# A change to a kernel

A Trainium2 kernel in raw Bass. Each change is traced through the code before it is run; then its result is given, and at the end why.

## The inputs

From the reference program:

~~~python
kernel_name = 'mk_seq_preln_d1_jaxref_r8_38cda3'
_drawn_inputs = setup_inputs
def setup_inputs(seed: int=0):
    np.random.seed(seed)
    _w = jnp.asarray
    def _L0_attn_setup():
        import jax, jax.numpy as jnp
        import numpy as np
        HEADS, D_MODEL, D_V = (16, 128, 64)
        D_K = D_MODEL // HEADS
        key = jax.random.key(seed)
        k1, k2, k3, k4, k5 = jax.random.split(key, 5)
        B, T = (2, 256)
        s = 1.0 / np.sqrt(D_MODEL)
        return {'x': jax.random.normal(k1, (B, T, D_MODEL), dtype=jnp.float32), 'Wq': jax.random.normal(k2, (D_MODEL, HEADS * D_K), dtype=jnp.float32) * s, 'Wk': jax.random.normal(k3, (D_MODEL, HEADS * D_K), dtype=jnp.float32) * s, 'Wv': jax.random.normal(k4, (D_MODEL, HEADS * D_V), dtype=jnp.float32) * s, 'Wo': jax.random.normal(k5, (HEADS * D_V, D_MODEL), dtype=jnp.float32) * (1.0 / np.sqrt(HEADS * D_V))}
    _L0_attn_in = _L0_attn_setup()
    def _L0_ffn_setup():
        import jax, jax.numpy as jnp
        import numpy as np
        NUM_EXPERTS = 8
        EXPERT_CAPACITY = 2.0
        key = jax.random.key(seed)
        k1, k2, k3, k4 = jax.random.split(key, 4)
        B, T, C, H, E = (4, 512, 128, 512, NUM_EXPERTS)
        x = jax.random.normal(k1, (B, T, C), jnp.float32)
        gate_w = jax.random.normal(k2, (C, E), jnp.float32) * 0.02
        w1 = jax.random.normal(k3, (E, C, H), jnp.float32) * 0.02
        w2 = jax.random.normal(k4, (E, H, C), jnp.float32) * 0.02
        return {'x': x, 'gate_w': gate_w, 'w1': w1, 'w2': w2}
    _L0_ffn_in = _L0_ffn_setup()
    _d = {'L0_attn_x': _L0_attn_in['x'], 'L0_attn_Wq': _L0_attn_in['Wq'], 'L0_attn_Wk': _L0_attn_in['Wk'], 'L0_attn_Wv': _L0_attn_in['Wv'], 'L0_attn_Wo': _L0_attn_in['Wo'], 'L0_ffn_gate_w': _L0_ffn_in['gate_w'], 'L0_ffn_w1': _L0_ffn_in['w1'], 'L0_ffn_w2': _L0_ffn_in['w2']}
    _x0 = _d['L0_attn_x']
    _d['L0_attn_x'] = jax.random.normal(jax.random.fold_in(jax.random.key(seed), 1), (16, 256, 128), dtype=_x0.dtype)
    del _x0
    return _d
def setup_inputs(seed=0):
    import zlib
    import numpy as np
    out = dict(_drawn_inputs(seed))
    spreads = {}
    factors = {'L0_ffn_gate_w': 5.358, 'L0_ffn_w1': 4.79, 'L0_ffn_w2': 4.711}
    for name, (base, spread) in spreads.items():
        noise = np.random.default_rng([zlib.crc32(name.encode()), seed]).standard_normal(out[name].shape)
        drawn = base * np.exp(spread * noise) if base else spread * noise
        out[name] = jnp.asarray(drawn.astype(out[name].dtype))
    for name, factor in factors.items():
        out[name] = (out[name] * factor).astype(out[name].dtype)
    return out
~~~

## The kernel

This version passes the check below. Parts that the changes do not touch are left out, as marked.

~~~python
import numpy as np
import concourse.bass as bass
from concourse import mybir
from contextlib import ExitStack
F32 = mybir.dt.float32
F32R = mybir.dt.float32r
BF16 = mybir.dt.bfloat16
U32 = mybir.dt.uint32
ALU = mybir.AluOpType
ACT = mybir.ActivationFunctionType
AX = mybir.AxisListType
P = 128
B, T, D = 16, 256, 128
TB = T // P
H, DK, DV = 16, 8, 64
HG = 4
G = H // HG
ROWS = P // HG
HALF = P // 2
UNITS = B * G
# ... lines 21 to 25 left out
RING = 2
# ... lines 27 to 47 left out
def bcast(ap, axis, n):
# ... lines 49 to 51 left out
    return ap.broadcast_to(shape)
def f32(ap):
    return ap.bitcast(F32)
def block_kernel(nc, x, w_q, w_k, w_v, w_o, gate_w, w1, w2, out):
    x_tiles = x.rearrange("b (t p) d -> p (b t) d", p=P)
    out_tiles = out.rearrange("b (t p) d -> p (b t) d", p=P)
    with ExitStack() as ctx:
# ... lines 59 to 62 left out
        def sem(name):
            return ctx.enter_context(nc.semaphore(name))
# ... lines 65 to 71 left out
        eps_sb = sb("eps_sb", [P, TB])
# ... lines 73 to 106 left out
        with ExitStack() as early:
            def sa(name, shape, dt=F32):
                return sb(name, shape, dt, early)
            k_diag_even = sa("k_diag_even", [P, G, HG, T], F32R)
            k_diag = [k_diag_even, sa("k_diag_odd", [P, G, HG, T], F32R)]
            qT = [sa(f"qT{r}", [P, G, T], F32R) for r in range(RING)]
# ... lines 113 to 148 left out
        toks = [sb(f"toks{r}", [P, LB, E * CAP], BF16) for r in range(RING)]
        assert nc.sbuf_base == early_end
        q_rows = nc.dram_tensor("q_rows", [H, 4, DK, T], F32).ap()
        k_rows = nc.dram_tensor("k_rows", [H, 4, DK, T], F32).ap()
        tok_rows = nc.dram_tensor("tok_rows", [P, CAP], BF16).ap()
        s0_ps = ps("s0_ps", [P, HG, P])
        s1_ps = ps("s1_ps", [P, HG, T])
        t_ps = [ps(f"t_ps{r}", [P, 512]) for r in range(RING)]
        ctx_ps = ps("ctx_ps", [P, 2, T])
        misc_ps = [ps(f"misc_ps{r}", [P, 512]) for r in range(RING)]
        pick_ps = [misc_ps[0][:, :].rearrange("p (e s) -> p e s", e=E),
                   s0_ps[:, :, :].rearrange("p i (a s) -> p (i a) s", a=2)]
        h_ps = [s1_ps[:, 2 * r:2 * r + 2, :] for r in range(RING)]
        y_ps = t_ps[1][:, :].rearrange("p (q d) -> p q d", q=QB)
        side_ps = t_ps[0]
        out_ps = ctx_ps[:, :, :].rearrange("p t (a d) -> p t a d", a=2)
        last_out_ps = [to.rearrange("p (t a d) -> p t a d", t=TB, a=2)
                       for to in (misc_ps[0][:, :], s0_ps[:, :, :].rearrange("p i q -> p (i q)"),
                                  t_ps[0][:, :], misc_ps[1][:, :])]
        last_place = [half for part in (xin_hi[0], xin_lo[0]) for half in
                      (part[:, 0:EP, :, :].rearrange("p e q s -> p e (q s)"),
                       part[:, EP:E, :, :].rearrange("p e q s -> p e (q s)"))]
        own_w_hi, own_w_lo = [k_diag[1][:, 0, k, :].rearrange("p (w c) -> p w c", w=2) for k in range(2)]
        own_hi = k_diag[1][:, 0, 2:4, :]
        own_ps = misc_ps[1][:, :].rearrange("p (w t) -> p w t", w=2)
        def w2_of(e):
            return w2_first[:, e, :, :] if e < EP else w2_rest[:, e - EP, :, :]
        def out_ps_of(b):
            return out_ps if b < LAST else last_out_ps[b - LAST]
        def place_of(b):
            return place[b % RING][:, :, :] if b < LAST else last_place[b - LAST]
        XPARTS = (0, 1, 4, 8, 12, 16)
        x_loaded = [sem(f"x_loaded{i}") for i in range(len(XPARTS) - 1)]
        wqk_loaded = sem("wqk_loaded")
        wv_loaded = sem("wv_loaded")
        wo_loaded = sem("wo_loaded")
        consts = sem("consts")
        consts2 = sem("consts2")
        zeroed = sem("zeroed")
        halves = sem("halves")
        w_hi = sem("w_hi")
        w_lo = sem("w_lo")
        bn1_done = sem("bn1_done")
        stats1 = sem("stats1")
        var1_done = sem("var1_done")
        rstd1_done = sem("rstd1_done")
        xn1_ready = sem("xn1_ready")
        xT_done = sem("xT_done")
        xT_hi_done = sem("xT_hi_done")
        xT_ready = sem("xT_ready")
        qk_done = sem("qk_done")
        qk_hi_done = sem("qk_hi_done")
        qk_lo_done = sem("qk_lo_done")
        qk_stored = sem("qk_stored")
        zeroed_own = sem("zeroed_own")
        signs = sem("signs")
        own_w = sem("own_w")
        own_done = sem("own_done")
        own_hi_done = sem("own_hi_done")
        own_ready = sem("own_ready")
        qk_loaded = sem("qk_loaded")
        v_done = sem("v_done")
        v_ready = sem("v_ready")
        s0_done = sem("s0_done")
        s1_done = sem("s1_done")
        max0 = sem("max0")
        max1 = sem("max1")
        exp0 = sem("exp0")
        exp1 = sem("exp1")
        filled0 = sem("filled0")
        inv0 = sem("inv0")
        inv1 = sem("inv1")
        normed = sem("normed")
        t_done = sem("t_done")
        t_act = sem("t_act")
        t_dve = sem("t_dve")
        ctx_done = sem("ctx_done")
# ... lines 226 to 280 left out
                batch(b, b % 2)
            with engine.Fori(2, STATIC // 2) as pair:
                for k in range(2):
                    batch(pair * 2 + k, k)
            for b in range(STATIC, B):
                batch(b, b % 2)
        def at(u, units):
            return isinstance(u, int) and u in units
        block = ctx.enter_context(nc.Block())
        @block.sync
        def _(sp):
            def load_x(i):
                part = slice(XPARTS[i] * TB, XPARTS[i + 1] * TB)
                sp.dma_start(x_all[:, part, :], x_tiles[:, part, :]).then_inc(x_loaded[i], 16)
            def load_rows(b, groups, loaded, heads=range(HG)):
                sp.dma_start(f32(qT[b % RING][:, groups, :]),
                             q_rows.rearrange("(j i) r d t -> (i r d) j t", j=G)[:, groups, :]).then_inc(loaded, 16)
                for i in heads:
                    sp.dma_start(f32(k_diag[b % RING][i * ROWS:(i + 1) * ROWS, groups, i, :]),
                                 k_rows.rearrange("(j i) r d t -> i (r d) j t", j=G)[i][:, groups, :]).then_inc(loaded, 16)
            w2_parts = w2.rearrange("e (k p) c -> p e k c", p=P)
            load_x(0)
            sp.dma_start(wv_raw[:, :], w_v).then_inc(wv_loaded, 16)
            load_x(1)
            sp.dma_start(wo_sb[:, :, :], w_o.rearrange("(c p) n -> p c n", p=P)).then_inc(wo_loaded, 16)
            sp.dma_start(gate_sb[:, :], gate_w).then_inc(wo_loaded, 16)
            for b in range(B):
                sp.wait_ge(qk_hi_done, b + 1)
                await_count(sp, qk_loaded, QK_LOADS * b)
                store_rows(sp, qk_hi, Q_HI)
                if b > 0:
                    store_rows(sp, qk_hi, K_HI)
                sp.wait_ge(qk_lo_done, b + 1)
                store_rows(sp, qk_lo, Q_LO)
                if b > 0:
                    store_rows(sp, qk_lo, K_LO)
                sp.wait_ge(qk_stored, QK_STORES * (b + 1))
                if b < RING:
                    sp.wait_ge(zeroed, 3 + 4 * b)
                await_count(sp, s1_done, G * (b - 1))
                if b == 0:
                    load_rows(b, slice(1, G), qk_loaded, range(2))
                else:
                    load_rows(b, slice(0, G), qk_loaded)
                if b == 1:
                    for i in range(2, len(XPARTS) - 1):
                        load_x(i)
                if b == 4:
                    sp.dma_start(w1_raw[:, :, :], w1.rearrange("e c h -> c e h")).then_inc(w1_loaded, 16)
                if b == 6:
                    sp.dma_start(w2_first[:, :, :, :], w2_parts[:, 0:EP, :, :]).then_inc(w2_loaded, 16)
            rows = tok_rows.rearrange("(b e) s -> b (e s)", e=E)
            def store_toks(p):
                part = slice(p * HALF, (p + 1) * HALF)
                sp.wait_ge(row_ready[p], 1)
                sp.dma_start(tok_rows[part, :], tok_row[:, :]).then_inc(row_stored, 16)
                sp.wait_ge(row_stored, 16 * (p + 1))
            def load_toks(i):
                await_count(sp, pick_ready, (i - 1) * LB)
                if i < RING:
                    sp.wait_ge(qk_done, B)
                    sp.wait_ge(xT_done, B)
                    sp.wait_ge(w_lo, 3)
                sp.dma_start(toks[i % RING][:, :, :],
                             bcast(rows[i * LB:(i + 1) * LB, :], 0, P)).then_inc(toks_loaded[i], 16)
            store_toks(0)
            load_toks(0)
            load_toks(1)
            sp.wait_ge(ctx_done, UNITS - G)
            sp.dma_start(w2_rest[:, :, :, :], w2_parts[:, EP:E, :, :]).then_inc(w2_loaded, 16)
            for i in range(RING, LOADS // 2):
                load_toks(i)
            store_toks(1)
            for i in range(LOADS // 2, LOADS):
                load_toks(i)
            with sp.Fori(0, B) as b:
                sp.wait_ge(out_ready, b + 1)
                sp.dma_start(out_tiles[:, bass.ds(b * TB, TB), :], x_all[:, bass.ds(b * TB, TB), :]).then_inc(stored, 16)
            sp.wait_ge(stored, 16 * B)
        @block.gpsimd
        def _(pool):
# ... lines 362 to 365 left out
            nc.gpsimd.memset(eps_sb[:, :], EPS).then_inc(consts, 1)
# ... lines 367 to 384 left out
            def half_products():
# ... lines 386 to 394 left out
                for at in (HALF - 1, P - 1):
                    nc.gpsimd.affine_select(out=half_masks[:, 1, :], in_=half_masks[:, 1, :], compare_op=ALU.not_equal,
                                            fill=MASKED, base=-at, pattern=[[0, HALF]], channel_multiplier=1).then_inc(halves, 1)
                    nc.gpsimd.affine_select(out=half_rows[:, 1, lower], in_=half_rows[:, 1, lower], compare_op=ALU.not_equal,
                                            fill=1.0, base=-at, pattern=[[0, HALF]], channel_multiplier=1).then_inc(halves, 1)
                    nc.gpsimd.affine_select(out=half_rows[:, 1, upper], in_=half_rows[:, 1, upper], compare_op=ALU.not_equal,
                                            fill=0.0, base=-at, pattern=[[0, HALF]], channel_multiplier=1).then_inc(halves, 1)
                    pool.wait_ge(halves, 7 if at < HALF else 10)
            def norm1_scale(b):
                pool.wait_ge(stats1, b + 1)
                nc.gpsimd.tensor_tensor(var1[:, :], mv1[:, :, 1], eps_sb[:, :], ALU.add).then_inc(var1_done, 1)
                pool.wait_ge(var1_done, b + 1)
                nc.gpsimd.tensor_tensor(rstd1[:, :], var1[:, :], neg_half[:, :], ALU.pow).then_inc(rstd1_done, 1)
            def norm_scale(b):
                pool.wait_ge(stats2, b + 1)
                nc.gpsimd.tensor_tensor(var2[:, :], mv2[:, :, 1], eps_sb[:, :], ALU.add).then_inc(var2_done, 1)
                pool.wait_ge(var2_done, b + 1)
                nc.gpsimd.tensor_tensor(rstd2[:, :], var2[:, :], neg_half[:, :], ALU.pow).then_inc(rstd2_done, 1)
            def split_w1(e):
                pool.wait_ge(w1_hi_done, e // 2 + 1)
                nc.gpsimd.tensor_tensor(w1_lo[:, e, :], w1_raw[:, e, :], f32(w1_hi[:, e, :]),
                                        ALU.subtract).then_inc(w1_ready, 1)
            def batch(b, par):
                for j in range(G):
                    u, r = b * G + j, j % RING
                    if j == 1 and has(b + 2, B):
                        norm1_scale(b + 2)
                    if j == 0 and has(b - 2, B):
                        norm_scale(b - 2)
                    if has(u, UNITS):
                        pool.wait_ge(inv0, u + 1)
                        await_count(pool, t_done, (u - 1) * 3)
                        nc.gpsimd.tensor_tensor(
                            probn[r][:, 0:HG * P].rearrange("p (i k) -> p i k", i=HG),
                            prob[r][:, 0:HG * P].rearrange("p (i k) -> p i k", i=HG),
                            bcast(inv[:, r, 0, :], 2, P), ALU.mult).then_inc(normed, 1)
                    if has(u, UNITS):
                        pool.wait_ge(inv1, u + 1)
                        nc.gpsimd.tensor_tensor(
                            probn[r][:, HG * P:].rearrange("p (i k) -> p i k", i=HG),
                            prob[r][:, HG * P:].rearrange("p (i k) -> p i k", i=HG),
                            bcast(inv[:, r, 1, :], 2, T), ALU.mult).then_inc(normed, 1)
                    if at(u, SPLIT_UNITS):
                        split_w1(u - SPLIT_UNITS[0])
            mask_shapes()
            norm1_scale(0)
# ... lines 441 to 446 stand in the diff
                           allow_small_or_imprecise_dtypes=True).then_inc(numbered, 1)
            batches(pool, batch)
            for e in range(len(SPLIT_UNITS), 4):
                split_w1(e)
            norm_scale(B - 2)
            for e in range(4, E):
                split_w1(e)
            norm_scale(B - 1)
            for m in range(B):
                parts = y_parts[m // QB % RING]
                pool.wait_ge(y_hi_ready, m + 1)
                nc.gpsimd.tensor_tensor(parts[:, :, m % EP, 1, :], y_sb[m % RING][:, :, :],
                                        f32(parts[:, :, m % EP, 0, :]), ALU.subtract).then_inc(y_lo_ready, 1)
        @block.scalar
        def _(act):
            act.dma_start(wqk_raw[:, 0, :], w_q).then_inc(wqk_loaded, 16)
            act.dma_start(wqk_raw[:, 1, :], w_k).then_inc(wqk_loaded, 16)
            act.wait_ge(wqk_loaded, 32)
            for w in range(2):
                nc.scalar.activation(wqk_hi[:, w, :], wqk_raw[:, w, :], ACT.Copy,
                                     scale=(DK ** -0.5 if w == 0 else 1.0)).then_inc(w_hi, 1)
            def zero_keys(r, j, done):
                act.wait_ge(consts, 4)
                nc.scalar.activation(k_diag[r][:, j, :, :].rearrange("p i t -> p (i t)"),
                                     eps_sb[:, 0:1].broadcast_to([P, HG * T]), ACT.Copy, scale=0.0).then_inc(done, 1)
            def repeat_weights():
                act.wait_ge(w_hi, 2)
                for w in range(2):
                    nc.scalar.activation(own_w_hi[:, w, :].rearrange("p (i r d) -> p i r d", i=HG, r=4),
                                         bcast(f32(wqk_hi[:, w, 0:HG * DK]).rearrange("p (i d) -> p i d", i=HG), 2, 4),
                                         ACT.Copy).then_inc(own_w, 1)
            def split_norms(b, par, source=misc_ps[0]):
                act.wait_ge(xT_done, b + 1)
                nc.scalar.activation(xT_hi[par][:, :], source[:, 0:T], ACT.Copy).then_inc(xT_hi_done, 1)
            def split_qk(b):
                act.wait_ge(qk_done, b + 1)
                await_count(act, qk_stored, QK_STORES * b)
                nc.scalar.activation(qk_hi[:, :, :], misc_ps[0][:, :].rearrange("p (a t) -> p a t", a=2),
                                     ACT.Copy).then_inc(qk_hi_done, 1)
            def copy_values(w, q, vb, source=misc_ps[0]):
                act.wait_ge(v_done, w + 1)
                await_count(act, ctx_done, w - q - G)
                nc.scalar.activation(v_sb[vb][:, q % 2, (q // 2) * 512:(q // 2 + 1) * 512],
                                     source[:, :], ACT.Copy).then_inc(v_ready, 1)
# ... lines 491 to 505 left out
                nc.scalar.activation(xg_hi[:, bass.ds(b * TB, TB), :], xn2[:, :, :], ACT.Copy).then_inc(xg_hi_done, 1)
            def split_w1(ep):
                pair = slice(2 * ep, 2 * ep + 2)
                if ep == 0:
                    act.wait_ge(w1_loaded, 16)
                    act.wait_ge(s1_done, UNITS - G)
                    act.wait_ge(s0_done, UNITS - G)
                nc.scalar.activation(w1_hi[:, pair, :], w1_raw[:, pair, :], ACT.Copy).then_inc(w1_hi_done, 1)
            def weights(p):
                act.wait_ge(route[p], 2)
                nc.scalar.activation(shifted[:, :, :], shifted[:, :, :], ACT.Exp).then_inc(weight_done[p], 1)
            def copy_xin(b):
                act.wait_ge(pick_done, b + 1)
                if b == 0:
                    act.wait_ge(s1_done, UNITS)
                    act.wait_ge(s0_done, UNITS)
                await_count(act, h_done, (b // QB - 1) * 16)
                nc.scalar.activation(xin_hi[b // QB % RING][:, :, b % QB, :], pick_ps[b % RING],
                                     ACT.Copy).then_inc(xin_hi_ready, 1)
            def gelu(n, k):
                act.wait_ge(h_done, 4 * n + k + 1)
                nc.scalar.activation(hT[n % RING][:, k // 2, 2 * (k % 2):2 * (k % 2) + 2, :],
                                     h_ps[k % 2], ACT.Gelu).then_inc(h_ready, 1)
            def split_y(m):
                act.wait_ge(y_ready, m + 1)
                if m == 0:
                    act.wait_ge(ctx_done, UNITS)
                    act.wait_ge(t_done, 3 * UNITS)
                await_count(act, out_done, (m // QB - 1) * QB)
                nc.scalar.activation(y_parts[m // QB % RING][:, :, m % EP, 0, :], y_sb[m % RING][:, :, :],
                                     ACT.Copy).then_inc(y_hi_ready, 1)
            def batch(b, par):
                for j in range(G):
                    u = b * G + j
                    r1, r2, rm = (j + 1) % RING, j % RING, (j + 1) % RING
                    if has(u + 1, UNITS):
# ... lines 542 to 549 stand in the diff
                        split_qk(b + 2)
                    if has(u - 1, UNITS):
                        copy_turned(u - 1, rm)
                    if at(u, (63,)):
                        copy_xin(0)
                    if has(u + 1, UNITS):
                        act.wait_ge(max1, u + 2)
                        exps(r1, 1, s1_ps, T, HG * P, exp1)
                    if has(u - 1, UNITS):
                        copy_turned_late(u - 1, rm)
                    if at(u, (63,)):
                        copy_xin(1)
                    if has(u + 2, UNITS):
                        copy_values(u + 2, (j + 2) % G, par if j < 2 else 1 - par)
                    if j == 1 and has(b - 2, B):
                        copy_xg(b - 2)
                    if at(u, (41,)):
                        weights(0)
                    if at(u, W1_UNITS):
                        split_w1(u - W1_UNITS[0])
            repeat_weights()
            split_norms(0, 0)
            zero_keys(0, 0, zeroed_own)
            act.wait_ge(wv_loaded, 16)
            nc.scalar.activation(wv_hi[:, :], wv_raw[:, :], ACT.Copy).then_inc(w_hi, 1)
            split_qk(0)
            act.wait_ge(qk_hi_done, 1)
            store_rows(act, qk_hi, K_HI)
            act.wait_ge(qk_lo_done, 1)
            store_rows(act, qk_lo, K_LO)
            zero_keys(0, 3, zeroed)
            split_norms(1, 1, misc_ps[1])
            act.wait_ge(max0, 1)
            exps(0, 0, s0_ps, P, 0, exp0)
            act.wait_ge(qk_stored, QK_STORES)
            act.wait_ge(zeroed, 3)
            for i in range(2, HG):
                act.dma_start(f32(k_diag[0][i * ROWS:(i + 1) * ROWS, 1:G, i, :]),
                              k_rows.rearrange("(j i) r d t -> i (r d) j t", j=G)[i][:, 1:G, :]).then_inc(qk_loaded, 16)
# ... lines 589 to 594 stand in the diff
            copy_xin(2)
            copy_turned_late(63, 1)
            copy_xin(3)
            nc.scalar.activation(holds_gelu[:, :], eps_sb[:, 0:1], ACT.Gelu)
            copy_xg(B - 2)
            for ep in range(len(W1_UNITS), EP):
                split_w1(ep)
            for n in range(B + 2):
                for b in GATHERED_AT.get(n, ()):
                    copy_xin(b)
                m = n - 2
                if n < B:
                    if n == 0:
                        act.wait_ge(v_done, UNITS)
                    if n == 1:
                        act.wait_ge(wo_done, UNITS)
                        act.wait_ge(qk_stored, QK_STORES * B)
                    await_count(act, y_done, n - 1)
                    for k in range(4):
                        if k == 2 and has(m, B):
                            split_y(m)
                        gelu(n, k)
                        if k == 1:
                            for b in GATHERED_AMID.get(n, ()):
                                copy_xin(b)
                        if n == 0 and k == 3:
                            copy_xin(4)
                        if n == 1 and k == 3:
                            copy_xg(B - 1)
                        if n == 2 and k == 3:
                            weights(1)
                            nc.scalar.activation(holds_gelu[:, :], eps_sb[:, 0:1], ACT.Gelu)
                    for b in GATHERED_AFTER.get(n, ()):
                        copy_xin(b)
                elif has(m, B):
                    split_y(m)
        @block.vector
        def _(dve):
# ... lines 633 to 642 left out
            def norm(dst, src, mv, rstd, done):
                for tb in range(TB):
                    last = nc.vector.tensor_scalar(dst[:, tb, :], src(tb), mv[:, tb, 0:1], rstd[:, tb:tb + 1],
                                                   ALU.subtract, ALU.mult)
                last.then_inc(done, 1)
            def split_qk_weights():
                dve.wait_ge(w_hi, 2)
                nc.vector.scalar_tensor_tensor(out=wqk_lo[:, 0, :], in0=wqk_raw[:, 0, :], scalar=DK ** -0.5,
                                               in1=f32(wqk_hi[:, 0, :]), op0=ALU.mult, op1=ALU.subtract).then_inc(w_lo, 1)
                nc.vector.tensor_tensor(wqk_lo[:, 1, :], wqk_raw[:, 1, :], f32(wqk_hi[:, 1, :]),
                                        ALU.subtract).then_inc(w_lo, 1)
            def sign_copies():
                dve.wait_ge(consts2, 1)
                for w, low in enumerate((ident[:, :].rearrange("p (a l c) -> p a l c", a=HG, l=2)[:, :, 1, :],
                                         ident[:, :].rearrange("p (a l c) -> p a l c", a=2 * HG, l=2)[:, :, 1, :])):
                    nc.vector.tensor_reduce(out=is_low[:, w:w + 1], in_=low, axis=AX.XY, op=ALU.add).then_inc(signs, 1)
                dve.wait_ge(signs, 2)
                nc.vector.tensor_scalar(hi_sign[:, :], is_low[:, :], -2.0, 1.0, ALU.mult, ALU.add).then_inc(signs, 1)
            def repeat_weights():
                dve.wait_ge(w_lo, 2)
                for w in range(2):
                    nc.vector.tensor_copy(own_w_lo[:, w, :].rearrange("p (i r d) -> p i r d", i=HG, r=4),
                                          bcast(wqk_lo[:, w, 0:HG * DK].rearrange("p (i d) -> p i d", i=HG), 2, 4)
                                          ).then_inc(own_w, 1)
            def split_own():
                dve.wait_ge(own_done, 1)
                dve.wait_ge(signs, 3)
                for w in range(2):
                    nc.vector.tensor_scalar(own_hi[:, w, :], own_ps[:, w, :], hi_sign[:, w:w + 1], None,
                                            ALU.mult).then_inc(own_hi_done, 1)
                dve.wait_ge(own_hi_done, 2)
                dve.wait_ge(zeroed_own, 1)
                nc.vector.scalar_tensor_tensor(out=qT[0][:, 0, :], in0=own_ps[:, 0, :], scalar=is_low[:, 0:1],
                                               in1=f32(own_hi[:, 0, :]), op0=ALU.mult, op1=ALU.add)
                for i in range(HG):
                    rows = slice(i * ROWS, (i + 1) * ROWS)
                    last = nc.vector.scalar_tensor_tensor(out=k_diag[0][rows, 0, i, :], in0=own_ps[rows, 1, :],
                                                          scalar=is_low[rows, 1:2], in1=f32(own_hi[rows, 1, :]),
                                                          op0=ALU.mult, op1=ALU.add)
                last.then_inc(own_ready, 1)
            def zero_keys(r, j):
                dve.wait_ge(consts, 4)
                nc.vector.tensor_scalar(k_diag[r][:, j, :, :].rearrange("p i t -> p (i t)"),
                                        eps_sb[:, 0:1].broadcast_to([P, HG * T]), 0.0, None, ALU.mult).then_inc(zeroed, 1)
            def norm1(b):
                dve.wait_ge(rstd1_done, b + 1)
                await_count(dve, xT_done, b)
                norm(xn1, lambda tb: x_all[:, b * TB + tb, :], mv1, rstd1, xn1_ready)
            def split_norms(b, par, source=misc_ps[0]):
                dve.wait_ge(xT_hi_done, b + 1)
                nc.vector.tensor_tensor(xT_lo[par][:, :], source[:, 0:T], f32(xT_hi[par][:, :]),
                                        ALU.subtract).then_inc(xT_ready, 1)
            def split_qk(b):
                dve.wait_ge(qk_hi_done, b + 1)
                nc.vector.tensor_tensor(qk_lo[:, :, :], misc_ps[0][:, :].rearrange("p (a t) -> p a t", a=2),
                                        f32(qk_hi[:, :, :]), ALU.subtract).then_inc(qk_lo_done, 1)
            def add_x(b):
                tiles = bass.ds(b * TB, TB)
                dve.wait_ge(wo_done, (b + 1) * G)
                nc.vector.tensor_tensor(x_all[:, tiles, :], misc_ps[1][:, 0:T].rearrange("p (t d) -> p t d", t=TB),
                                        x_all[:, tiles, :], ALU.add).then_inc(x1_ready, 1)
            def norm2_stats(b):
                dve.wait_ge(x1_ready, b + 1)
                await_count(dve, rstd2_done, b)
                norm_stats(lambda tb: x_all[:, b * TB + tb, :], bn6b, mv2, bn2_done, b + 1, stats2)
            def norm2(b):
                dve.wait_ge(rstd2_done, b + 1)
                await_count(dve, x2T_done, b)
                await_count(dve, xg_lo_done, b)
                norm(xn2, lambda tb: x_all[:, b * TB + tb, :], mv2, rstd2, xn2_ready)
            def copy_gate(b, source):
                dve.wait_ge(gate_done, b + 1)
                nc.vector.tensor_copy(gate_logit[:, bass.ds(b * TB, TB), :],
                                      source[:, 0:TB * E].rearrange("p (t e) -> p t e", t=TB)).then_inc(gate_ready, 1)
            def copy_x2T(b, source):
                dve.wait_ge(x2T_done, b + 1)
                await_count(dve, gate_done, b)
                nc.vector.tensor_copy(xn2T[:, :], source[:, 0:T]).then_inc(x2T_ready, 1)
            def split_xg(b):
                dve.wait_ge(xg_hi_done, b + 1)
                tiles = bass.ds(b * TB, TB)
                nc.vector.tensor_tensor(xg_lo[:, tiles, :], xn2[:, :, :], f32(xg_hi[:, tiles, :]),
# ... lines 725 to 741 left out
            def softmax(p):
# ... lines 743 to 749 left out
                for tb in range(TB):
                    last = nc.vector.tensor_tensor(
                        probs[:, tb, :, :], shifted[:, :, :].rearrange("p (b t) e -> p t b e", t=TB)[:, tb, :, :],
                        bcast(inv_total[:, :].rearrange("p (b t) -> p t b", t=TB)[:, tb, :], 2, E), ALU.mult)
# ... lines 754 to 829 left out
            def scale_y(m):
# ... lines 831 to 836 left out
                nc.vector.tensor_tensor(y_sb[m % RING][:, :, :], y_ps, bcast(chances, 2, D), ALU.mult).then_inc(y_ready, 1)
            def batch(b, par):
                for j in range(G):
                    u = b * G + j
# ... lines 841 to 852 left out
                    if j == 0 and has(b - 3, B):
                        if at(u, (44,)):
                            dve.wait_ge(probsT_done[0], 1)
                        copy_gate(b - 3, misc_ps[0])
                        if at(u, (44,)):
# ... lines 858 to 873 left out
                    if j == 3 and has(b + 2, B):
                        split_qk(b + 2)
# ... lines 876 to 879 left out
                    if at(u, (63,)):
# ... lines 881 to 887 left out
                    if at(u, (40,)):
                        shift_logits(0)
                    if at(u, (42,)):
                        softmax(0)
                    if at(u, TOP_UNITS):
                        for s in TOP_UNITS[u]:
                            top_round(0, s)
                    if at(u, (60,)):
                        tops(0)
                    if at(u, (61,)):
                        picks(0)
                    if at(u, (62,)):
                        picks(1)
                    if at(u, (63,)):
                        split_xin(0)
                        picks(3)
                        split_xin(1)
                    if has(u + 1, UNITS):
                        dve.wait_ge(exp1, u + 2)
                        nc.vector.reciprocal(inv[:, r1, 1, :], sums[:, r1, 1, :]).then_inc(inv1, 1)
            sign_copies()
            dve.wait_ge(x_loaded[0], 16)
            norm_stats(lambda tb: x_all[:, tb, :], bn6, mv1, bn1_done, 1, stats1)
            norm1(0)
            split_qk_weights()
            repeat_weights()
            split_norms(0, 0)
            dve.wait_ge(x_loaded[1], 16)
            norm_stats(lambda tb: x_all[:, TB + tb, :], bn6, mv1, bn1_done, 2, stats1)
            zero_keys(0, 1)
            zero_keys(0, 2)
            split_qk(0)
            split_own()
            norm1(1)
            dve.wait_ge(s0_done, 1)
            nc.vector.tensor_reduce(out=neg_max[:, 0, 0, :], in_=s0_ps[:, :, :], axis=AX.X, op=ALU.max, negate=True).then_inc(max0, 1)
            dve.wait_ge(w_hi, 3)
            nc.vector.tensor_tensor(wv_lo[:, :], wv_raw[:, :], f32(wv_hi[:, :]), ALU.subtract).then_inc(w_lo, 1)
            split_norms(1, 1, misc_ps[1])
            dve.wait_ge(s1_done, 1)
            nc.vector.tensor_reduce(out=neg_max[:, 0, 1, :], in_=s1_ps[:, :, :], axis=AX.X, op=ALU.max, negate=True).then_inc(max1, 1)
# ... lines 929 to 941 stand in the diff
            copy_turned(63, 1)
            picks(4)
            split_xin(3)
            copy_context(63, 1)
            picks(5)
            norm2(B - 2)
            dve.wait_ge(twiceT_done[0], 1)
            copy_gate(B - 3, side_ps)
            slots(0)
            split_xg(B - 2)
            copy_x2T(B - 2, side_ps)
            add_x(B - 1)
            norm2_stats(B - 1)
            split_xin(4)
            norm2(B - 1)
            for n in range(B + 2):
                for b in GATHERED_AT.get(n, ()):
                    take_gathered(b)
                if n == 1:
                    copy_gate(B - 2, side_ps)
                    split_xg(B - 1)
                if n == 2:
                    copy_gate(B - 1, side_ps)
                    shift_logits(1)
                if n == 7:
                    slots(1)
                for b in GATHERED_AMID.get(n, ()):
                    split_xin(b)
                    picks(b + 2)
                if n == 3:
                    softmax(1)
                for s in TOPS_AHEAD.get(n, ()):
                    top_round(1, s)
                if n == 5:
                    tops(1)
# ... lines 977 to 1006 left out
        def _(pe):
# ... lines 1008 to 1023 left out
            def queries_keys(xb):
                for w in range(2):
                    last = split_product(misc_ps[0][:, w * T:(w + 1) * T], wqk_hi[:, w, :], wqk_lo[:, w, :],
                                         xT_hi[xb][:, :], xT_lo[xb][:, :])
                last.then_inc(qk_done, 1)
# ... lines 1029 to 1033 left out
            def first_scores(q, kb):
                nc.tensor.matmul(s0_ps[:, :, :], qT[kb][:, q, 0:P], k_diag[kb][:, q, :, 0:P], start=False, stop=True,
                                 skip_group_check=True).then_inc(s0_done, 1)
            def second_scores(q, kb):
# ... lines 1038 to 1044 left out
                for rows, i in tiles:
                    last = nc.tensor.matmul(s1_ps[:, i:i + 2, :], qT[kb][rows, q, P:T], k_diag[kb][rows, q, i:i + 2, :],
# ... lines 1047 to 1066 left out
            def contexts(w, g, vb, r):
                pe.wait_ge(t_act, w * 2 + 2)
                pe.wait_ge(t_dve, w + 1)
                pe.wait_ge(v_ready, w - g + 2 * (g // 2) + 2)
# ... lines 1071 to 1083 left out
            def project(w, g, r):
                for tb in range(TB):
                    for c in range(2):
                        last = nc.tensor.matmul(misc_ps[1][:, tb * D:(tb + 1) * D], ctxT[r][:, c, tb * P:(tb + 1) * P],
                                                wo_sb[:, 2 * g + c, :], start=(g == 0 and tb == 0 and c == 0),
                                                stop=(g == G - 1 and c == 1), skip_group_check=True)
# ... lines 1090 to 1110 left out
            def gather(b):
                pe.wait_ge(pick_ready, b + 1)
                if b < RING:
                    pe.wait_ge(*((v_ready, UNITS), (exp0, UNITS))[b])
# ... lines 1115 to 1163 left out
            def batch(b, par):
                for j in range(G):
                    u = b * G + j
                    r1, r2, rm = (j + 1) % RING, j % RING, (j + 1) % RING
                    if has(u + 1, UNITS):
                        await_count(pe, exp1, u + 1)
                        second_scores((j + 1) % G, par if j < 3 else 1 - par)
                    if has(u - 2, UNITS):
                        w, g = u - 2, (j - 2) % G
                        vb = par if j >= 2 else 1 - par
                        contexts(w, g, vb, r2)
                    if j == 2 and has(b + 2, B):
                        await_count(pe, v_ready, u + 2)
                        turn_first_norms(b + 2)
                    if j == 3 and has(b + 2, B):
                        pe.wait_ge(xT_ready, b + 3)
                        await_count(pe, v_ready, u + 2)
                        queries_keys(par)
                    if j == 0 and has(b - 3, B):
                        pe.wait_ge(x2T_ready, b - 2)
                        pe.wait_ge(v_ready, u + 2 if has(u + 1, UNITS) else UNITS)
                        gate(b - 3, misc_ps[0])
                        if at(u, (44,)):
# ... lines 1187 to 1189 left out
                    if j == 1 and has(b - 2, B):
                        pe.wait_ge(xn2_ready, b - 1)
                        pe.wait_ge(v_ready, u + 2 if has(u + 1, UNITS) else UNITS)
                        await_count(pe, gate_ready, b - 2 if has(b - 3, B) else 0)
                        turn_norms(b - 2, misc_ps[0])
                    if has(u - 3, UNITS):
                        w, g = u - 3, (j - 3) % G
# ... lines 1197 to 1204 left out
                    if at(u, (62,)):
                        gather(0)
                    if at(u, (63,)):
                        gather(1)
                    if has(u + 2, UNITS):
                        w, q = u + 2, (j + 2) % G
                        xb = par if j < 2 else 1 - par
                        await_count(pe, v_ready, w)
                        if at(u, (0,)):
                            pe.wait_ge(qk_lo_done, 2)
                        if at(u, (44,)):
                            pe.wait_ge(rounds[0], 1)
                        if j == 0:
                            await_count(pe, gate_ready, b - 2 if has(b - 3, B) else 0)
                        if j == 1:
                            await_count(pe, x2T_ready, b - 1 if has(b - 2, B) else 0)
                        if j == 2 and has(b + 2, B):
                            pe.wait_ge(xT_ready, b + 3)
                        if j == 3 and has(b + 2, B):
                            pe.wait_ge(qk_lo_done, b + 3)
                        values(q, xb)
                    if has(u + 2, UNITS):
                        if j == 2:
                            pe.wait_ge(qk_loaded, QK_LOADS * (b + 2))
                        await_count(pe, filled0, u + 2)
                        first_scores((j + 2) % G, par if j < 2 else 1 - par)
            turn_first_norms(0)
            pe.wait_ge(w_hi, 2)
            pe.wait_ge(w_lo, 2)
            pe.wait_ge(xT_ready, 1)
            queries_keys(0)
            own_queries_keys()
            nc.tensor.matmul(s0_ps[:, :, :], ident_bf[:, :], bcast(causal[:, :], 1, HG), start=True, stop=True)
            pe.wait_ge(own_ready, 1)
            first_scores(0, 0)
            pe.wait_ge(halves, 10)
            second_scores(0, 0)
            turn_first_norms(1, misc_ps[1])
            pe.wait_ge(w_hi, 3)
            pe.wait_ge(w_lo, 3)
            pe.wait_ge(qk_lo_done, 1)
# ... lines 1246 to 1256 stand in the diff
            contexts(62, 2, 1, 0)
            pe.wait_ge(ctx_ready, 62)
            project(61, 1, 1)
            turn_last(63, 1)
            gather(3)
            contexts(63, 3, 1, 1)
            hidden(0, 0)
            hidden(0, 1)
            pe.wait_ge(ctx_ready, 63)
            project(62, 2, 0)
            pe.wait_ge(x2T_ready, B - 2)
            pe.wait_ge(t_act, 2 * UNITS)
            gate(B - 3, side_ps)
            turn_tops(0)
            hidden(0, 2)
            pe.wait_ge(ctx_ready, 64)
            project(63, 3, 1)
            hidden(0, 3)
            pe.wait_ge(gate_ready, B - 2)
            pe.wait_ge(slots_ready[0], 4)
            pe.wait_ge(xn2_ready, B - 1)
            turn_norms(B - 2, side_ps)
            gather(4)
            for n in range(1, B + 2):
                for b in GATHERED_AT.get(n, ()):
                    gather(b)
                if has(n, B):
                    hidden(n, 0)
                    hidden(n, 1)
                    if n == 1:
                        pe.wait_ge(x2T_ready, B - 1)
                        gate(B - 2, side_ps)
                for b in GATHERED_AMID.get(n, ()):
                    gather(b)
                if n == 2:
# ... lines 1292 to 1345 left out
~~~

## The check

Each version is built for the chip and then run in the instruction-level simulator with its race detector on. The run must end, and the outputs must be finite and agree with the reference within bounds. A version can fail by a data race, a semaphore race, a deadlock, NaN or inf, wrong values, a read of memory that it has not written, or a refusal by the build. The simulator fills memory that was never written with NaN and refuses most reads of bytes that still belong to an earlier tile.

## Change 1, to the kernel above

~~~diff
--- before.py
+++ after.py
@@ -441,6 +441,9 @@
             pool.wait_ge(rstd1_done, 1)
             half_products()
             norm1_scale(1)
+            for j in range(1, G):
+                nc.gpsimd.tensor_scalar(k_diag[1][:, j, :, :].rearrange("p i t -> p (i t)"),
+                                        eps_sb[:, 0:1].broadcast_to([P, HG * T]), 0.0, None, ALU.mult).then_inc(zeroed, 1)
             nc.gpsimd.iota(tok_no[:, :], pattern=[[P, TB]], base=0, channel_multiplier=1,
                            allow_small_or_imprecise_dtypes=True).then_inc(numbered, 1)
             nc.gpsimd.iota(col_no[:, :], pattern=[[1, T]], base=0, channel_multiplier=0,
@@ -542,8 +545,6 @@
                         act.wait_ge(max0, u + 2)
                         await_count(act, normed, u * 2)
                         exps(r1, 0, s0_ps, P, 0, exp0)
-                    if at(u, (0,)):
-                        split_qk(1)
                     if j == 2 and has(b + 2, B):
                         split_norms(b + 2, par)
                     if j == 3 and has(b + 2, B):
@@ -589,6 +590,7 @@
             copy_values(0, 0, 0)
             act.wait_ge(max1, 1)
             exps(0, 1, s1_ps, T, HG * P, exp1)
+            split_qk(1)
             copy_values(1, 1, 0, misc_ps[1])
             batches(act, batch)
             copy_turned(63, 1)
@@ -929,13 +931,12 @@
             dve.wait_ge(exp0, 1)
             nc.vector.reciprocal(inv[:, 0, 0, :], sums[:, 0, 0, :]).then_inc(inv0, 1)
             nc.vector.tensor_copy(s0_ps[:, :, :], bcast(causal[:, :], 1, HG)).then_inc(filled0, 1)
+            zero_keys(1, 0)
             dve.wait_ge(exp1, 1)
             nc.vector.reciprocal(inv[:, 0, 1, :], sums[:, 0, 1, :]).then_inc(inv1, 1)
             dve.wait_ge(s0_done, 2)
             nc.vector.tensor_reduce(out=neg_max[:, 1, 0, :], in_=s0_ps[:, :, :], axis=AX.X, op=ALU.max, negate=True).then_inc(max0, 1)
             split_qk(1)
-            for j in range(G):
-                zero_keys(1, j)
             batches(dve, batch)
             copy_context(62, 0)
             split_xin(2)
@@ -1246,11 +1247,11 @@
             values(0, 0)
             pe.wait_ge(xT_ready, 2)
             values(1, 0, misc_ps[1])
+            pe.wait_ge(v_ready, 1)
+            queries_keys(1)
             pe.wait_ge(qk_loaded, QK_LOADS)
             pe.wait_ge(filled0, 1)
             first_scores(1, 0)
-            pe.wait_ge(v_ready, 1)
-            queries_keys(1)
             batches(pe, batch)
             turn(63, 1)
             gather(2)
~~~

### Trace

1. The hunks in order.
   - Pool, after `norm1_scale(1)`: three `tensor_scalar` writes of zero to `k_diag[1][:, j]`, j = 1, 2, 3, each adding 1 to `zeroed`.
   - Act, `batch`: `split_qk(1)` leaves unit 0.
   - Act, prologue: `split_qk(1)` stands after `exps(0, 1, ...)` and before `copy_values(1, ...)`. It reads `misc_ps[0]`, writes `qk_hi` and raises `qk_hi_done`.
   - DVE: `zero_keys(1, 0)` moves up, after the `filled0` copy; the loop over four j goes.
   - PE: `v_ready >= 1` and `queries_keys(1)` move ahead of `qk_loaded`, `filled0` and `first_scores(1, 0)`.

2. Pool operands. The output is SBUF F32R [128, 1024] and the input is `eps_sb` [128, 1] broadcast to 1024, so no PSUM is involved. Pool itself wrote `eps_sb`, and each core reads its own partitions. `norm1_scale` has already read it behind the printed prologue. The operand form matches the one DVE uses.

3. Do the Pool writes hit `own_w_hi`, `own_w_lo` or `own_hi`? All three views index `k_diag[1][:, 0, ...]`, and Pool starts at j = 1, so the bytes are disjoint. Whether another tensor shares that space is decided in left-out allocation lines.

4. DVE `zero_keys(1, 0)` covers the three views. Their last uses are `split_own` on DVE and the PE product of `own_queries_keys`. DVE has passed `own_done`, `s0_done >= 1` (whose product follows `own_ready`) and `exp0 >= 1`. The overwrite follows every reader.

5. PE move. `queries_keys(1)` writes `misc_ps[0]`, last read by `copy_values(0, 0, 0)`, which raises `v_ready` to 1; PE waits for that. `xT_ready >= 2` is already passed. Act's `split_qk(1)` awaits `qk_done >= 2`, now raised ahead of the wait on `qk_loaded`. Act's own loads are issued earlier in its stream, and SP's need nothing from this product. No cycle appears. DVE reaches `split_qk(1)` after `s0_done >= 2`, which needs the batch-0 loads and `filled0`; both come without it. At unit 0 PE's `values` waits `qk_lo_done >= 2` before it reuses the bank, so that order survives.

6. Count of `zeroed`. First buffer: Act `zero_keys(0, 3, zeroed)` gives 1 and DVE `zero_keys(0, 1)`, `(0, 2)` give 2, so 3. Second buffer: Pool 3 plus DVE 1, so 4. The total is 7. SP's `sp.wait_ge(zeroed, 3 + 4 * b)` asks 3 at b = 0 and 7 at b = 1. The value 7 needs every increment, so the b = 1 loads are covered.

7. Does 3 still mean the first buffer is zeroed? Formerly the four later increments sat on DVE behind `exp0` and `exp1`, which Act raises after its own `zero_keys(0, 3)`, and DVE's two came earlier on its queue. So the first three increments were always the right ones.
   Pool's new ones wait only on what `norm1_scale(1)` waits on: `stats1 >= 2` and its own counts. DVE raises `stats1` to 2 before it issues `zero_keys(0, 1)`. Pool can therefore add 3 with none of the first-buffer zeroing done, and nothing orders it after Act.

8. Do SP's other waits close this at b = 0? `qk_lo_done >= 1` comes from DVE's `split_qk(0)`, issued after its two zeroings, so those are probably behind. Act's `zero_keys(0, 3, zeroed)` is issued after Act's key stores; `qk_stored` reaching its count shows only that the stores landed, not that the later activation has run. With DVE 2 + Pool 1 = 3, SP's wait passes while Act's zero of `k_diag[0][:, 3]` may be pending. SP then loads `k_diag[0]` groups 1 to 3 for heads 0 and 1, which include j = 3.
   Act's own `act.wait_ge(zeroed, 3)` guards its heads 2 and 3 in the same way: different mixtures of increments satisfy it.

9. Consequence. The wait at 3 is met, after DVE's two, by interchangeable increments from Pool and Act. In usual timing the short zeroing may well finish before the stores land, so values could come out right, but no line provides the order. The Act zero and the SP load are also a possible data race on the same bytes, as a result of the ambiguous wait.

10. Ranking. The ambiguous threshold on `zeroed` exists on every schedule and is met at batch 0, ahead of any value error. The harm from the overlap of bytes depends on timing. No build refusal or deadlock was found in the printed lines. The forecast is a semaphore race on `zeroed >= 3`.

Verdict before the run: it fails with a semaphore race (chance of passing: 5 in 100).

### Result

The version failed with a semaphore race.

~~~text
SemaphoreRace: SP (I-65) waits for semaphore $110 zeroed >= 3, which can be met by Pool (I-460) (incremented it to 3) and also by Activation (I-921) (incremented it to 6): on hardware the wait may pass after either.
~~~

## Trying a fix

Steps 7 and 8 found this fault: Pool (I-460) brings `zeroed` to 3, while Act's zeroing (I-921) only comes as 6, so SP's wait for 3 (I-65) proves nothing. Act's `act.wait_ge(zeroed, 3)` has the same slip. Pool's three zeroings need their own count.

~~~diff
--- before.py
+++ after.py
@@ -186,4 +186,5 @@
         consts2 = sem("consts2")
         zeroed = sem("zeroed")
+        zeroed_pool = sem("zeroed_pool")
         halves = sem("halves")
         w_hi = sem("w_hi")
@@ -317,5 +318,7 @@
                 sp.wait_ge(qk_stored, QK_STORES * (b + 1))
                 if b < RING:
-                    sp.wait_ge(zeroed, 3 + 4 * b)
+                    sp.wait_ge(zeroed, 3 + b)
+                if b == 1:
+                    sp.wait_ge(zeroed_pool, 3)
                 await_count(sp, s1_done, G * (b - 1))
                 if b == 0:
@@ -444,5 +447,5 @@
             for j in range(1, G):
                 nc.gpsimd.tensor_scalar(k_diag[1][:, j, :, :].rearrange("p i t -> p (i t)"),
-                                        eps_sb[:, 0:1].broadcast_to([P, HG * T]), 0.0, None, ALU.mult).then_inc(zeroed, 1)
+                                        eps_sb[:, 0:1].broadcast_to([P, HG * T]), 0.0, None, ALU.mult).then_inc(zeroed_pool, 1)
             nc.gpsimd.iota(tok_no[:, :], pattern=[[P, TB]], base=0, channel_multiplier=1,
                            allow_small_or_imprecise_dtypes=True).then_inc(numbered, 1)
~~~

`zeroed` now gets three first-buffer increments, and DVE's fourth follows them through its own queue and `exp0 >= 1`. Both waits for 3 are then exact. At batch 1, 4 on `zeroed` and 3 on `zeroed_pool` cover the second buffer. One semaphore is added. The remaining risks are a left-out wait on `zeroed` and a second fault in the moved `split_qk(1)` or `queries_keys(1)`; neither shows in the printed lines. Chance of passing: 85 in 100.

The patched version passed the check.

The pass, in the simulator and not on a chip, confirms that with Pool's three increments on `zeroed_pool` no other increment can stand in for Activation's at either wait for 3. The patch cures the fault: batch 1 still waits for all four zeroings of the second buffer, as 1 + 3. It gives up no part of the change and adds no wait beyond those zeroings. The moved `split_qk(1)` and `queries_keys(1)` were not tested alone.

## Why change 1 failed

The message decides the case: the wait for 3 could be met by Pool's increment as well as by Activation's, and nothing orders Pool's after the wait or after the three increments that the wait means to count. An uncounted increment that can stand in for a counted one is safe only when it is ordered after the wait or after the increments that the wait counted. Before the change, DVE's place behind `exp0` gave the second-buffer increments that order.

On a chip the wait could pass with Activation's zeroing of `k_diag[0][:, 3]` pending; SP's key load then has no order against it, and a late zero would erase loaded keys. `qk_stored` does not close this, since none of the batch-0 stores waits for the activation. This was not run on a chip.

The trace in hindsight. The forecast before the first run was right, and steps 7 and 8 decided it. Recounted, 1 + 2 = 3 for the first buffer and 3 + 1 = 4 for the second give 7. A count of 6 at Activation's increment fits DVE 2, Pool 3 and Activation 1, with DVE's `zero_keys(1, 0)` still to come.

Step 3 left the allocation of `k_diag[1]` open, and step 4 rests on `own_queries_keys`, whose body is left out. The patched version keeps the Pool writes and DVE's moved `zero_keys(1, 0)`, so its pass settles those doubts for the simulator only. The possible byte race of step 9 hangs on the same wait, and the patched version no longer leaves room for it.

To carry over. When part of a job that counts on a shared semaphore moves to another engine, list every increment that can arrive before each intermediate threshold; a correct final total does not protect a wait for the first few.
